# A change to a kernel

A Trainium2 kernel in raw Bass. Each change is traced through the code before it is run; then its result is given, and at the end why.

## The inputs

From the reference program:

~~~python
kernel_name = 'mk_adj_resnorm_d1_adj_r2_350559'
_drawn_inputs = setup_inputs
def setup_inputs(seed: int=0):
    np.random.seed(seed)
    _w = jnp.asarray
    def _rec_inputs():
        import jax
        import jax.numpy as jnp
        _gk = jax.random.key(seed)
        x = -0.006082 + 1.001 * jax.random.normal(jax.random.fold_in(_gk, 1), (32, 256, 64), jnp.float32)
        _a = jax.random.bernoulli(jax.random.fold_in(_gk, 2), 0.0078125, (32, 256, 256))
        _a = jnp.logical_or(_a, jnp.swapaxes(_a, -1, -2))
        _a = jnp.logical_or(_a, jnp.eye(256, dtype=bool))
        _af = _a.astype(jnp.float32)
        _af = _af * jax.random.uniform(jax.random.fold_in(_gk, 3), (32, 256, 256), jnp.float32, 0.05, 4.42607)
        adj = _af
        return (x, adj)
    x, adj = _rec_inputs()
    def _L0_gnn_setup():
        import jax, jax.numpy as jnp
        import numpy as np
        key = jax.random.key(seed)
        ks = jax.random.split(key, 6)
        B, N, F, H, O = (2, 256, 64, 192, 64)
        x = jax.random.normal(ks[0], (B, N, F), dtype=jnp.float32)
        adj = jax.random.normal(ks[1], (B, N, N), dtype=jnp.float32)
        W1 = jax.random.normal(ks[2], (2 * F, H), dtype=jnp.float32) * (1.0 / np.sqrt(2 * F))
        b1 = jax.random.normal(ks[3], (H,), dtype=jnp.float32) * 0.02
        W2 = jax.random.normal(ks[4], (H, O), dtype=jnp.float32) * (1.0 / np.sqrt(H))
        b2 = jax.random.normal(ks[5], (O,), dtype=jnp.float32) * 0.02
        return {'x': x, 'adj': adj, 'W1': W1, 'b1': b1, 'W2': W2, 'b2': b2}
    _L0_gnn_all = _L0_gnn_setup()
    _L0_gnn_in = {k: v for k, v in _L0_gnn_all.items() if k in ('W1', 'b1', 'W2', 'b2')}
    del _L0_gnn_all
    return {'x': x, 'adj': adj, 'L0_gnn_W1': _L0_gnn_in['W1'], 'L0_gnn_b1': _L0_gnn_in['b1'], 'L0_gnn_W2': _L0_gnn_in['W2'], 'L0_gnn_b2': _L0_gnn_in['b2']}
def setup_inputs(seed=0):
    import zlib
    import numpy as np
    out = dict(_drawn_inputs(seed))
    spreads = {}
    factors = {'L0_gnn_b1': 3.735}
    for name, (base, spread) in spreads.items():
        noise = np.random.default_rng([zlib.crc32(name.encode()), seed]).standard_normal(out[name].shape)
        drawn = base * np.exp(spread * noise) if base else spread * noise
        out[name] = jnp.asarray(drawn.astype(out[name].dtype))
    for name, factor in factors.items():
        out[name] = (out[name] * factor).astype(out[name].dtype)
    return out
~~~

## The kernel

This version passes the check below. Parts that the changes do not touch are left out, as marked.

~~~python
from contextlib import ExitStack
import numpy as np
import concourse.bass as bass
from concourse import mybir
ALU = mybir.AluOpType
ACT = mybir.ActivationFunctionType
F32 = mybir.dt.float32
BF16 = mybir.dt.bfloat16
F16 = mybir.dt.float16
I32 = mybir.dt.int32
AX = mybir.AxisListType
GRAPHS, N, F, H, O = 32, 256, 64, 192, 64
EPS = 1e-5
P = 128
NT = N // P
PAIRS = GRAPHS // 2
HT = H - P
TILES = 2 * NT
X_CHUNKS = 4
# ... lines 20 to 28 left out
BIG_SLOTS = len(CAPS) - NSMALL
def slots_given(rank):
    return sum(c > rank for c in CAPS)
UNITS = [
# ... lines 33 to 44 left out
NU = len(UNITS)
BANKS = 3
# ... lines 47 to 55 left out
NHOT = BIG_SLOTS + 1
GENERAL_STEPS = 7
CONSTS = {}
def constants():
    p = np.arange(P)[:, None]
    node = np.arange(TILES * P)[None, :] % N
    parts = dict(
        ident=np.eye(P),
# ... lines 64 to 68 left out
        before=(p < np.arange(P)[None, :]) + MARK * np.eye(P),
# ... lines 70 to 74 left out
    at = 0
    for name, a in parts.items():
        CONSTS[name] = (at, a.shape[1])
        at += a.shape[1]
    return np.ascontiguousarray(np.concatenate(list(parts.values()), axis=1).astype(np.float32))
class Pair:
    def __init__(self, i, offset, general=False):
        base = PAIRS if general else 0
        self.n = 2 * i + (offset + base)
        self.half = i + (offset + base) // 2
        self.side = offset % 2
        self.data = 2 * i + offset
        self.general = general
# ... lines 88 to 97 stand in the diff
    out_v = out.rearrange("(g two) (t p) f -> g p (two t) f", two=2, p=P)
    xT_v = xT.rearrange("f (g n) -> g f n", n=2 * N)
    with ExitStack() as ctx:
        def sb(name, shape, dt=F32):
            return ctx.enter_context(nc.sbuf_tensor(name, shape, dt))
        def bank(name):
            return ctx.enter_context(nc.psum_tensor(name, [P, 512], F32))
        def sem(name):
            return ctx.enter_context(nc.semaphore(name))
# ... lines 107 to 109 left out
        def const(name):
            at, n = CONSTS[name]
            return cst[:, at:at + n]
        ident = sb("ident", [P, P], BF16)
# ... lines 114 to 116 left out
        before = sb("before", [P, P], BF16)
# ... lines 118 to 128 left out
        ones32 = sb("ones32", [P, P])
        x_all = sb("x_all", [P, X_CHUNKS, GRAPHS * N * F // P // X_CHUNKS])
        x_max = sb("x_max", [P, X_CHUNKS])
        x_max1 = sb("x_max1", [P, 1])
        x_top = sb("x_top", [1, 1])
        w_abs = sb("w_abs", [F, H])
# ... lines 135 to 178 left out
        y_sb = sb("y_sb", [P, TILES, O])
        z = sb("z", [P, TILES, O])
        stats = sb("stats", [P, TILES, 6])
        apart, within, across = sb("apart", [P, TILES]), sb("within", [P, TILES]), sb("across", [P, TILES])
        mean = sb("mean", [P, TILES])
# ... lines 184 to 189 stand in the diff
        by = bank("by")
        ring = [bank(f"ring{i}") for i in range(BANKS)]
        consts_loaded, weights_loaded = sem("consts_loaded"), sem("weights_loaded")
        consts_ready, weights_ready = sem("consts_ready"), sem("weights_ready")
        x_all_loaded = [sem(f"x_all_loaded{c}") for c in range(X_CHUNKS)]
        scale_step = sem("scale_step")
        w_sums_ready, x_turned, x_top_spread = sem("w_sums_ready"), sem("x_turned"), sem("x_top_spread")
# ... lines 197 to 199 left out
        stored = [sem(f"stored{s}") for s in range(2)]
# ... lines 201 to 211 left out
        over_ready = sem("over_ready")
# ... lines 213 to 217 left out
        u_ready, u_copied = sem("u_ready"), sem("u_copied")
        v_ready, vh_ready = sem("v_ready"), sem("vh_ready")
        vl_ready = sem("vl_ready")
# ... lines 221 to 226 left out
        permT_ready, permT_copied = sem("permT_ready"), sem("permT_copied")
        y_ready, y_copied = sem("y_ready"), sem("y_copied")
# ... lines 229 to 234 stand in the diff
        general_step = sem("general_step")
        block = ctx.enter_context(nc.Block())
        def general_loop(eng, body, after=None):
            eng.wait_ge(over_all, 1)
            needed = eng.value_load(over_int[0:1, 0:1], min_val=0, max_val=GRAPHS * N * N)
            with eng.If(needed > 0):
                with eng.Fori(0, PAIRS // 2) as i:
                    for side in range(2):
                        pair = Pair(i, side, general=True)
                        eng.wait_ge(normed, pair.n)
                        body(pair)
# ... lines 246 to 248 left out
        def _(eng):
            eng.dma_start(cst[:, :], consts[:, :]).then_inc(consts_loaded, 16)
            def load_adj(pair):
                if not pair.general and pair.follows(2):
                    eng.wait_ge(masks_ready, pair.n - 1)
                eng.dma_start(adj_sb[pair.side][:, :, :], adj_v[pair.data]).then_inc(adj_loaded[pair.side], 16)
            def load_xT(pair):
                if not pair.general and pair.follows(2):
                    eng.wait_ge(v_ready, 2 * (pair.n - 1))
                eng.dma_start(xT_sb[pair.side][:, :], xT_v[pair.data]).then_inc(xT_loaded[pair.side], 16)
            def load_x(pair):
                if not pair.general and pair.follows(2):
                    eng.wait_ge(xb_ready, pair.n - 1)
                eng.dma_start(x_sb[pair.side][:, :, :], x_v[pair.data]).then_inc(x_loaded[pair.side], 16)
# ... lines 263 to 275 stand in the diff
            eng.dma_start(w1b[:, :], w1[F:2 * F, :]).then_inc(weights_loaded, 16)
            for half in range(2):
                rows = slice(half * HT, half * HT + HT)
                eng.dma_start(b1t[rows, :], b1[P:H].rearrange("(h one) -> h one", one=1)).then_inc(weights_loaded, 16)
                eng.dma_start(w2t[rows, half, :], w2[P:H, :]).then_inc(weights_loaded, 16)
            eng.dma_start(b1m[:, :], b1[0:P].rearrange("(h one) -> h one", one=1)).then_inc(weights_loaded, 16)
            eng.dma_start(w2m[:, :], w2[0:P, :]).then_inc(weights_loaded, 16)
            eng.dma_start(b2b[:, :], b2.rearrange("(one o) -> one o", one=1).broadcast_to([P, O])
                          ).then_inc(weights_loaded, 16)
# ... lines 285 to 302 stand in the diff
                load_adj(pair)
                load_xT(pair)
                load_x(pair)
                store(pair)
            def all_stored():
                for side in range(2):
                    eng.wait_ge(stored[side], 16 * PAIRS)
            general_loop(eng, general, all_stored)
        @block.gpsimd
        def _(eng):
            def split_x(pair):
                eng.wait_ge(xh_ready, pair.n + 1)
                if pair.follows(1):
                    eng.wait_ge(xm_ready, pair.n)
                eng.tensor_tensor(xr[:, :, :], x_sb[pair.side][:, :, :], xh[:, :, :],
                                  ALU.subtract).then_inc(xr_ready, 1)
                eng.wait_ge(xm_ready, pair.n + 1)
                eng.wait_ge(xr_ready, pair.n + 1)
                eng.tensor_tensor(xl[:, :, :], xr[:, :, :], xm[:, :, :], ALU.subtract).then_inc(xl_ready, 1)
            def residual(pair):
                eng.wait_ge(degrees_ready, TILES * (pair.n + 1))
                eng.tensor_tensor(db[:, :, :], deg[pair.side][:, :].unsqueeze(2).broadcast_to([P, TILES, F]),
                                  b2b[:, :].unsqueeze(1).broadcast_to([P, TILES, F]), ALU.mult).then_inc(db_ready, 1)
                eng.wait_ge(db_ready, pair.n + 1)
                if pair.follows(2):
                    eng.wait_ge(z_added, pair.n - 1)
                eng.tensor_tensor(xb[pair.side][:, :, :], db[:, :, :], x_sb[pair.side][:, :, :],
                                  ALU.add).then_inc(xb_ready, 1)
            def count_over(pair):
# ... lines 332 to 352 stand in the diff
            for to, name in ((ident, "ident"), (signs, "signs"), (tie_row, "tie_row"), (neg_given, "neg_given"),
                             (before, "before"), (small_marks, "small_marks")):
                eng.copy(to[:, :], const(name)).then_inc(consts_ready, 1)
            def degrees(pair):
                eng.wait_ge(masks_ready, pair.n + 1)
                if pair.follows(2):
                    eng.wait_ge(xb_ready, pair.n - 1)
                for c in range(TILES):
                    eng.activation(junk[:, c, :], mask[pair.side][:, c, :], ACT.Copy,
                                   accum_out=deg[pair.side][:, c:c + 1]).then_inc(degrees_ready, 1)
            def ranks(pair):
# ... lines 364 to 366 left out
                for c in range(TILES):
                    g = c // NT
                    last = eng.activation(junk2[:, c, :], bx0[:, g * N:g * N + N], ACT.Sign,
                                          bias=neg_key[:, c:c + 1], accum_out=rank[:, c:c + 1])
                last.then_inc(ranks_ready, 1)
            def high_x(pair):
                eng.wait_ge(x_loaded[pair.side], 16 * (pair.half + 1))
                if pair.follows(1):
                    eng.wait_ge(xs_ready, pair.n)
                eng.copy(xh[:, :, :], x_sb[pair.side][:, :, :]).then_inc(xh_ready, 1)
            def middle_x(pair):
                eng.wait_ge(xr_ready, pair.n + 1)
                eng.copy(xm[:, :, :], xr[:, :, :]).then_inc(xm_ready, 1)
            def copy_maskT(pair):
                for g, b in enumerate((bx1, bx2)):
                    eng.wait_ge(maskT_ready, 2 * pair.n + g + 1)
                    if pair.follows(1):
                        eng.wait_ge(slots_ready, 2 * (pair.n - 1) + g + 1)
                    eng.copy(maskT[:, g * NT:g * NT + NT, :].rearrange("p t r -> p (t r)"),
                             b[:, :]).then_inc(maskT_copied, 1)
            def copy_slots(pair):
                if not pair.general and pair.follows(1):
                    eng.wait_ge(hot_ready, NHOT * pair.n)
                for g, b in enumerate((bx0, bx1)):
                    eng.wait_ge(slots_ready, 2 * pair.n + g + 1)
                    eng.copy(slotT[:, g * NT:g * NT + NT, :].rearrange("p t r -> p (t r)"),
                             b[:, :]).then_inc(slots_copied, 1)
            def look_over(pair):
                eng.wait_ge(excess_ready, pair.n + 1)
                eng.wait_ge(over_added, pair.n + 1)
                eng.activation(excess_junk[:, :], bx3[0:1, :], ACT.Relu, accum_out=over[:, :]).then_inc(over_ready, 1)
            def copy_xs(pair):
                eng.wait_ge(xs_ready, pair.n + 1)
                if pair.follows(1):
                    eng.wait_ge(u_ready, 2 * pair.n)
                eng.copy(xs[:, :], bx2[0:F, :]).then_inc(xs_copied, 1)
            def copy_u(pair):
# ... lines 404 to 411 left out
            def high_v(pair, g):
                eng.wait_ge(v_ready, 2 * pair.n + g + 1)
                if not pair.general and pair.follows(2):
                    eng.wait_ge(gathered, NU * (pair.n - 1))
                b = (bx2, bx1)[g]
                eng.copy(vh[pair.side][:, g * NT:g * NT + NT, :].rearrange("p t h -> p (t h)"),
                         b[:, 0:NT * H]).then_inc(vh_ready, 1)
            def copy_permT(pair):
                eng.wait_ge(permT_ready, pair.n + 1)
                if pair.follows(1):
                    eng.wait_ge(z_ready, pair.n)
                eng.copy(permT[:, :, :].rearrange("p t n -> p (t n)"), bx3[:, :].bitcast(BF16)).then_inc(permT_copied, 1)
            def copy_y(pair):
                eng.wait_ge(y_ready, pair.n + 1)
                if pair.follows(1):
# ... lines 427 to 482 stand in the diff
                    eng.wait_ge(u_copied, 2 * pair.n)
                for c in range(TILES):
                    eng.matmul(bx0[:, c * P:c * P + P], deg16[pair.side][:, c:c + 1].to_broadcast([P, P]),
                               ident[:, :], start=True, stop=False)
                    last = eng.matmul(bx0[:, c * P:c * P + P], ones[0:1, :], tie_row[0:1, c * P:c * P + P],
                                      start=False, stop=True)
# ... lines 489 to 495 stand in the diff
                            last = eng.matmul(b[:, k * N:k * N + N], mask[pair.side][:, g * NT + t, k * P:k * P + P],
# ... lines 497 to 508 stand in the diff
                                          deg16[pair.side][:, g * NT + t:g * NT + t + 1].to_broadcast([P, P]),
                                          perm[pair.side][:, g * NT + t, :], start=(t == 0),
                                          stop=(pair.general and t == NT - 1))
                    if not pair.general:
                        last = eng.matmul(bx3[:, g * N:g * N + N], ones[0:1, :], neg_given[0:1, g * N:g * N + N],
                                          start=False, stop=True)
                last.then_inc(excess_ready, 1)
            def number_slots(pair):
                for g, b in enumerate((bx0, bx1)):
                    eng.wait_ge(maskT_copied, 2 * pair.n + g + 1)
                    eng.matmul(b[:, 0:N], before[:, :], maskT[:, g * NT, :], start=True, stop=True)
                    eng.matmul(b[:, N:2 * N], ones[:, :], maskT[:, g * NT, :], start=True, stop=False)
                    eng.matmul(b[:, N:2 * N], before[:, :], maskT[:, g * NT + 1, :], start=False,
                               stop=True).then_inc(slots_ready, 1)
            def sort_x(pair):
# ... lines 524 to 526 left out
                for g in range(2):
                    for s, (t, part) in enumerate(steps):
                        last = eng.matmul(bx2[0:F, g * N:g * N + N], part[:, g * NT + t, :],
                                          perm[pair.side][:, g * NT + t, :], start=(s == 0),
# ... lines 531 to 536 stand in the diff
                for g in range(2):
                    last = eng.matmul(bx1[g * HT:g * HT + HT, 0:N], w1ab[:, P:H], xs[:, g * N:g * N + N],
                                      start=True, stop=True, skip_group_check=True)
# ... lines 540 to 549 stand in the diff
                                      w1n[0:F, :], start=True, stop=True)
                last.then_inc(v_ready, 1)
            def turn_perm(pair, next_started=True):
                eng.wait_ge(perm_ready, pair.n + 1)
                eng.wait_ge(sums_started, 3 * (pair.n + (2 if next_started else 1)))
                if not pair.general:
                    eng.wait_ge(over_ready, pair.n + (2 if next_started else 1))
                to = bx3[:, :].bitcast(BF16)
                for g in range(2):
                    for r in range(NT):
                        for t in range(NT):
                            at = (g * NT + r) * N + t * P
                            last = eng.transpose(to[:, at:at + P], perm[pair.side][:, g * NT + t, r * P:r * P + P],
                                                 ident[:, :])
                last.then_inc(permT_ready, 1)
            def project(pair):
# ... lines 566 to 571 left out
                for g in range(2):
                    for r in range(NT):
# ... lines 574 to 576 left out
                        last = eng.matmul(to, st[pair.side][:, cols], w2ts[:, g, :], start=False, stop=True)
                last.then_inc(y_ready, 1)
            def unsort_y(pair):
                eng.wait_ge(y_copied, pair.n + 1)
                eng.wait_ge(permT_copied, pair.n + 1)
                for g in range(2):
                    for t in range(NT):
                        at = TILES * O + (g * NT + t) * O
                        for r in range(NT):
                            last = eng.matmul(by[:, at:at + O], permT[:, g * NT + r, t * P:t * P + P],
                                              y_sb[:, g * NT + r, :], start=(r == 0), stop=(r == NT - 1))
                last.then_inc(z_ready, 1)
            def gather_into(side, b, tile, selection, n):
                steps = [(k, part) for k in range(NT) for part in (vh, vl)]
                if tile == "main":
                    for g in range(2):
                        for s, (k, part) in enumerate(steps):
                            last = eng.matmul(b[:, g * n:g * n + n], part[side][:, g * NT + k, 0:P],
                                              selection(g * NT + k), start=(s == 0), stop=(s == len(steps) - 1))
                else:
                    for s, (k, part) in enumerate(steps):
                        for g in range(2):
                            last = eng.matmul(b[g * HT:g * HT + HT, 0:n], part[side][:, g * NT + k, P:H],
# ... lines 600 to 602 left out
            def gather(pair, unit):
                tile, s0, s1, _ = UNITS[unit]
                c0, n = unit_cols(unit)
                if unit == 0:
                    eng.wait_ge(vl_ready, 2 * (pair.n + 1))
                eng.wait_ge(hot_ready, NHOT * pair.n + min(s1, NHOT))
                if unit >= BANKS:
                    eng.wait_ge(shifted, NSHIFT * pair.n + SHIFTS_BEFORE[unit - BANKS + 1])
                else:
                    before_it = max(u for u in range(NU) if u % BANKS == unit)
                    if pair.follows(1):
                        eng.wait_ge(shifted, NSHIFT * (pair.n - 1) + SHIFTS_BEFORE[before_it + 1])
# ... lines 615 to 673 stand in the diff
                    eng.wait_ge(general_hot, pair.data * N + s + 1)
                    gather_into(pair.side, ring[0], "main", lambda c: hot[0][:, c, 0:N], N)
                    gather_into(pair.side, ring[1], "tail", lambda c: hot[0][:, c, 0:N], N
                                ).then_inc(general_gathered, 1)
                project(pair)
                turn_perm(pair, next_started=False)
                unsort_y(pair)
            general_loop(eng, general)
        @block.vector
        def _(eng):
            eng.memset(over_sum[:, :], 0.0).then_inc(over_added, 1)
            for half in range(2):
# ... lines 686 to 690 left out
            def masks(pair):
                eng.wait_ge(adj_loaded[pair.side], 16 * (pair.half + 1))
                if pair.follows(2):
                    eng.wait_ge(excess_ready, pair.n - 1)
                eng.tensor_scalar(mask[pair.side][:, :, :], adj_sb[pair.side][:, :, :], 0.0, None,
                                  ALU.is_gt).then_inc(masks_ready, 1)
            def degree_keys(pair):
                eng.wait_ge(degrees_ready, TILES * (pair.n + 1))
                eng.tensor_copy(deg16[pair.side][:, :], deg[pair.side][:, :]).then_inc(degrees_copied, 1)
                if pair.follows(1):
                    eng.wait_ge(ranks_ready, pair.n)
                eng.scalar_tensor_tensor(out=neg_key[:, :], in0=deg[pair.side][:, :], scalar=-1.0,
                                         in1=const("neg_tie_col"), op0=ALU.mult,
                                         op1=ALU.add).then_inc(degrees_copied, 1)
            def permutation(pair):
                eng.wait_ge(ranks_ready, pair.n + 1)
                if pair.follows(2):
                    eng.wait_ge(permT_ready, pair.n - 1)
                for c in range(TILES):
                    last = eng.tensor_scalar(perm[pair.side][:, c, :], signs[:, :], rank[:, c:c + 1], None,
                                             ALU.is_equal)
                last.then_inc(perm_ready, 1)
            def scale_weights():
# ... lines 714 to 737 left out
                eng.tensor_scalar(down[:, :], power[:, :].bitcast(F32), 2.0 ** (1 - TOP), None,
                                  ALU.mult).then_inc(scale_step, 1)
                eng.tensor_tensor(w1s[:, :], w1a[:, :], w1b[:, :], ALU.add).then_inc(scale_step, 1)
                eng.wait_ge(scale_step, X_CHUNKS + 10)
                up = up_bits[:, :].bitcast(F32)
                eng.tensor_scalar(w1n[:, :], w1b[:, :], up[0:F, :], -1.0, ALU.mult, ALU.mult
                                  ).then_inc(weights_ready, 1)
                eng.tensor_scalar(w1ab[:, :], w1s[:, :], up[0:F, :], None, ALU.mult).then_inc(weights_ready, 1)
                eng.tensor_scalar(b1ms[:, :], b1m[:, :], up, None, ALU.mult).then_inc(weights_ready, 1)
                eng.tensor_scalar(b1ts[:, :], b1t[:, :], up, None, ALU.mult).then_inc(weights_ready, 1)
                eng.wait_ge(weights_ready, 2)
                eng.tensor_scalar(w2ms[:, :], w2m[:, :], down[:, 0:1], None, ALU.mult).then_inc(weights_ready, 1)
                eng.tensor_scalar(w2ts[:, :, :], w2t[:, :, :], down[:, 0:1], None, ALU.mult).then_inc(weights_ready, 1)
# ... lines 751 to 756 stand in the diff
                if pair.general:
# ... lines 758 to 760 left out
                eng.scalar_tensor_tensor(out=sm[side][:, :, :].rearrange("p g r -> p (g r)"),
                                         in0=um[side][:, :, :].rearrange("p g r -> p (g r)"), scalar=0.0,
                                         in1=bx3[:, :], op0=ALU.max, op1=ALU.mult).then_inc(sums_started, 1)
# ... lines 764 to 768 left out
            def rest_v(pair, g):
                eng.wait_ge(vh_ready, 2 * pair.n + g + 1)
                if not pair.general and pair.follows(2):
                    eng.wait_ge(gathered, NU * (pair.n - 1))
                c = slice(g * NT, g * NT + NT)
                eng.tensor_tensor(vl[pair.side][:, c, :].rearrange("p t h -> p (t h)"), (bx2, bx1)[g][:, 0:NT * H],
                                  vh[pair.side][:, c, :].rearrange("p t h -> p (t h)"),
                                  ALU.subtract).then_inc(vl_ready, 1)
            def selections(pair, first, last):
# ... lines 778 to 794 left out
            def views(pair, unit, segment, b, start=0):
                tile, s0, _, _ = UNITS[unit]
                _, n = unit_cols(unit)
                first, slots = segment
# ... lines 799 to 817 left out
            def add(pair, unit):
# ... lines 819 to 826 left out
                for first, slots in UNITS[unit][3]:
# ... lines 828 to 848 left out
                    eng.tensor_reduce(part, turned, AX.X, ALU.add).then_inc(reduced, 1)
                    eng.wait_ge(reduced, 2 * pair.n + k + 1)
                    if done or pair.follows(1):
                        eng.wait_ge(added, NADD * pair.n + done)
                    eng.tensor_tensor(to, to, part, ALU.add).then_inc(added, 1)
                    done += 1
            def normalise(pair):
# ... lines 856 to 861 stand in the diff
                eng.wait_ge(z_added, pair.n + 1)
                for c in range(TILES):
                    eng.bn_stats(stats[:, c, :], z[:, c, :]).then_inc(stats_ready, 1)
# ... lines 865 to 958 stand in the diff
                tail = tmp[1][:, 0:N]
                with eng.Fori(0, N) as s:
                    number = pair.data * N + s
                    done = number * GENERAL_STEPS
                    mark = const("marks")[:, bass.ds(s, 1)]
                    slot = const("iota")[:, bass.ds(s, 1)]
# ... lines 965 to 972 left out
                    eng.scalar_tensor_tensor(out=tmp[0][:, :], in0=bx3[:, :], scalar=slot, in1=tmp[0][:, :],
                                             op0=ALU.is_gt, op1=ALU.mult).then_inc(general_step, 1)
                    for g in range(2):
                        rows = slice(g * HT, g * HT + HT)
                        eng.scalar_tensor_tensor(out=tail[rows, :], in0=bx3[rows, g * N:g * N + N],
                                                 scalar=slot[rows, :], in1=tail[rows, :],
                                                 op0=ALU.is_gt, op1=ALU.mult).then_inc(general_step, 1)
                    eng.wait_ge(general_step, done + 5)
                    eng.scalar_tensor_tensor(out=sf, in0=tmp[0][:, :], scalar=0.0, in1=sf,
                                             op0=ALU.max, op1=ALU.add).then_inc(general_step, 1)
                    eng.scalar_tensor_tensor(out=st[side][:, :], in0=tail, scalar=0.0, in1=st[side][:, :],
                                             op0=ALU.max, op1=ALU.add).then_inc(general_step, 1)
# ... lines 985 to 991 stand in the diff
    from concourse.bass_utils import run_bass_kernel_spmd
    nc = bacc.Bacc("TRN2", target_bir_lowering=False, num_devices=1)
    x = np.ascontiguousarray(inputs["x"])
    arrays = {
        "x": x,
        "xT": np.ascontiguousarray(x.reshape(GRAPHS * N, F).T),
# ... lines 998 to 1009 left out
~~~

## The check

Each version is built for the chip and then run in the instruction-level simulator with its race detector on. The run must end, and the outputs must be finite and agree with the reference within bounds. A version can fail by a data race, a semaphore race, a deadlock, NaN or inf, wrong values, a read of memory that it has not written, or a refusal by the build. The simulator fills memory that was never written with NaN and refuses most reads of bytes that still belong to an earlier tile.

## Change 1, to the kernel above

~~~diff
--- before.py
+++ after.py
@@ -88,10 +88,8 @@
         self.i, self.offset = i, offset
     def follows(self, k):
         return not isinstance(self.n, int) or self.n >= k
-    def next(self):
-        return Pair(self.i, self.offset + 1, self.general)
-    def prev(self):
-        return Pair(self.i, self.offset - 1, self.general)
+    def at(self, distance):
+        return Pair(self.i, self.offset + distance, self.general)
 def build(nc, x, xT, adj, w1, b1, w2, b2, consts, out):
     x_v = x.rearrange("(g two) (t p) f -> g p (two t) f", two=2, p=P)
     adj_v = adj.rearrange("(g two) (t p) k -> g p (two t) k", two=2, p=P)
@@ -184,6 +182,7 @@
         spread = sb("spread", [P, TILES])
         std = sb("std", [P, TILES])
         rstd = sb("rstd", [P, TILES])
+        centred = sb("centred", [P, TILES, O])
         idle = sb("idle", [P, 1])
         o_sb = both("o_sb", [P, TILES, O])
         bx0, bx1, bx2, bx3 = (bank(f"bx{i}") for i in range(4))
@@ -229,6 +228,7 @@
         z_ready, z_added = sem("z_ready"), sem("z_added")
         stats_ready, moments_ready = sem("stats_ready"), sem("moments_ready")
         std_ready, rstd_ready = sem("std_ready"), sem("rstd_ready")
+        mean_ready, centred_ready = sem("mean_ready"), sem("centred_ready")
         normed = sem("normed")
         over_all = sem("over_all")
         general_hot, general_gathered = sem("general_hot"), sem("general_gathered")
@@ -263,13 +263,12 @@
             def store(pair):
                 eng.wait_ge(normed, pair.n + 1)
                 eng.dma_start(out_v[pair.data], o_sb[pair.side][:, :, :]).then_inc(stored[pair.side], 16)
-            def body(pair, first=False, ahead=True):
-                if ahead:
-                    load_adj(pair.next().next())
-                    load_xT(pair.next().next())
-                    load_x(pair.next().next())
+            def body(pair, first=False):
+                load_adj(pair)
+                load_xT(pair.at(-1))
+                load_x(pair)
                 if not first:
-                    store(pair.prev())
+                    store(pair.at(-4))
             load_adj(Pair(0, 0))
             load_x(Pair(0, 0))
             eng.dma_start(w1a[:, :], w1[0:F, :]).then_inc(weights_loaded, 16)
@@ -285,18 +284,19 @@
             x_all_v = x.rearrange("g n f -> (g n f)").rearrange("(p c m) -> p c m", p=P, c=X_CHUNKS)
             for c in range(X_CHUNKS):
                 eng.dma_start(x_all[:, c, :], x_all_v[:, c, :]).then_inc(x_all_loaded[c], 16)
+            load_adj(Pair(0, 1))
+            load_x(Pair(0, 1))
             load_xT(Pair(0, 0))
-            load_adj(Pair(0, 1))
+            load_adj(Pair(0, 2))
             load_xT(Pair(0, 1))
-            load_x(Pair(0, 1))
-            body(Pair(0, 0), first=True)
-            body(Pair(0, 1))
-            with eng.Fori(1, (PAIRS - 2) // 2) as i:
+            load_x(Pair(0, 2))
+            body(Pair(0, 3), first=True)
+            with eng.Fori(2, PAIRS // 2) as i:
                 body(Pair(i, 0))
                 body(Pair(i, 1))
-            body(Pair(0, PAIRS - 2), ahead=False)
-            body(Pair(0, PAIRS - 1), ahead=False)
-            store(Pair(0, PAIRS - 1))
+            load_xT(Pair(0, PAIRS - 1))
+            for left in range(4, 0, -1):
+                store(Pair(0, PAIRS - left))
             for side in range(2):
                 eng.wait_ge(stored[side], 16 * (PAIRS // 2))
             def general(pair):
@@ -332,21 +332,46 @@
                 eng.wait_ge(over_ready, pair.n + 1)
                 eng.wait_ge(over_added, pair.n + 1)
                 eng.tensor_tensor(over_sum[:, :], over_sum[:, :], over[:, :], ALU.add).then_inc(over_added, 1)
-            def prepare(pair):
-                split_x(pair)
-                residual(pair)
-                if not pair.general:
-                    count_over(pair)
+            def scale(pair):
+                eng.wait_ge(mean_ready, pair.n + 1)
+                if pair.follows(1):
+                    eng.wait_ge(normed, pair.n)
+                eng.tensor_tensor(centred[:, :, :], z[:, :, :],
+                                  mean[:, :].unsqueeze(2).broadcast_to([P, TILES, O]), ALU.subtract
+                                  ).then_inc(centred_ready, 1)
+                eng.wait_ge(rstd_ready, pair.n + 1)
+                eng.wait_ge(centred_ready, pair.n + 1)
+                if pair.follows(2):
+                    eng.wait_ge(stored[pair.side], 16 * pair.half)
+                eng.tensor_tensor(o_sb[pair.side][:, :, :], centred[:, :, :],
+                                  rstd[:, :].unsqueeze(2).broadcast_to([P, TILES, O]), ALU.mult).then_inc(normed, 1)
+            def body(pair, order=True, prepare=True, finish=True):
+                if prepare:
+                    residual(pair.at(1))
+                if finish:
+                    scale(pair.at(-1))
+                if order:
+                    split_x(pair.at(2))
+                if prepare and not pair.general:
+                    count_over(pair.at(1))
             eng.wait_ge(weights_loaded, 16 * 9)
-            eng.wait_ge(consts_ready, 7)
-            prepare(Pair(0, 0))
-            prepare(Pair(0, 1))
-            with eng.Fori(1, PAIRS // 2) as i:
-                prepare(Pair(i, 0))
-                prepare(Pair(i, 1))
+            body(Pair(0, -2), prepare=False, finish=False)
+            body(Pair(0, -1), finish=False)
+            body(Pair(0, 0), finish=False)
+            body(Pair(0, 1))
+            with eng.Fori(1, PAIRS // 2 - 1) as i:
+                body(Pair(i, 0))
+                body(Pair(i, 1))
+            body(Pair(0, PAIRS - 2), order=False)
+            body(Pair(0, PAIRS - 1), order=False, prepare=False)
+            body(Pair(0, PAIRS), order=False, prepare=False)
             eng.wait_ge(over_added, PAIRS + 1)
             eng.tensor_copy(over_int[:, :], over_sum[:, :]).then_inc(over_all, 1)
-            general_loop(eng, prepare)
+            def general(pair):
+                body(pair.at(-2), prepare=False, finish=False)
+                body(pair.at(-1), order=False, finish=False)
+                body(pair.at(1), order=False, prepare=False)
+            general_loop(eng, general)
         @block.scalar
         def _(eng):
             eng.wait_ge(consts_loaded, 16)
@@ -427,56 +452,62 @@
                     eng.wait_ge(z_ready, pair.n)
                 eng.copy(y_sb[:, :, :].rearrange("p t o -> p (t o)"), by[:, 0:TILES * O]).then_inc(y_copied, 1)
             def deviation(pair):
-                eng.wait_ge(moments_ready, 5 * (pair.n + 1))
+                eng.wait_ge(moments_ready, 4 * (pair.n + 1))
                 if pair.follows(1):
                     eng.wait_ge(rstd_ready, pair.n)
                 eng.activation(std[:, :], spread[:, :], ACT.Sqrt, scale=1.0 / O,
                                bias=const("eps")).then_inc(std_ready, 1)
-            def body(pair, prepare=True, finish=True):
-                new, old = pair.next(), pair.prev()
+            def body(pair, order=True, prepare=True, turn=True, finish=True):
+                new, old, second = pair.at(1), pair.at(-1), pair.at(2)
+                if prepare:
+                    copy_maskT(new)
+                    if not pair.general:
+                        look_over(new)
                 if finish:
-                    copy_permT(old)
+                    copy_y(old)
+                if prepare:
+                    copy_xs(new)
+                    copy_slots(new)
+                    copy_u(new)
+                if finish:
+                    deviation(old)
+                if order:
+                    degrees(second)
                 if prepare:
                     high_v(new, 0)
                     high_v(new, 1)
-                    high_x(new)
-                    degrees(new)
-                    middle_x(new)
-                if finish:
-                    copy_y(old)
-                if prepare:
-                    ranks(new)
-                    copy_maskT(new)
-                if finish:
-                    deviation(old)
-                if prepare:
-                    copy_slots(new)
-                    if not pair.general:
-                        look_over(new)
-                    copy_xs(new)
-                    copy_u(new)
-            body(Pair(0, -1), finish=False)
+                if turn:
+                    copy_permT(pair)
+                if order:
+                    high_x(second)
+                    ranks(second)
+                    middle_x(second)
+            body(Pair(0, -2), prepare=False, turn=False, finish=False)
+            body(Pair(0, -1), turn=False, finish=False)
             body(Pair(0, 0), finish=False)
             body(Pair(0, 1))
             with eng.Fori(1, PAIRS // 2 - 1) as i:
                 body(Pair(i, 0))
                 body(Pair(i, 1))
-            body(Pair(0, PAIRS - 2))
-            body(Pair(0, PAIRS - 1), prepare=False)
-            body(Pair(0, PAIRS), prepare=False)
+            body(Pair(0, PAIRS - 2), order=False)
+            body(Pair(0, PAIRS - 1), order=False, prepare=False)
+            body(Pair(0, PAIRS), order=False, prepare=False, turn=False)
             def general(pair):
-                body(pair.prev(), finish=False)
-                body(pair.next(), prepare=False)
+                body(pair.at(-2), prepare=False, turn=False, finish=False)
+                body(pair.at(-1), order=False, turn=False, finish=False)
+                body(pair, order=False, prepare=False, finish=False)
+                body(pair.at(1), order=False, prepare=False, turn=False)
             general_loop(eng, general)
         @block.tensor
         def _(eng):
             eng.wait_ge(consts_ready, 7)
-            eng.wait_ge(scale_step, X_CHUNKS + 1)
-            eng.matmul(ring[0][:, 0:H], ones32[0:F, :], w_abs[:, :], start=True, stop=True).then_inc(w_sums_ready, 1)
-            eng.wait_ge(scale_step, X_CHUNKS + 2)
-            eng.matmul(ring[1][0:1, 0:P], x_max1[:, :], const("ident"), start=True, stop=True).then_inc(x_turned, 1)
-            eng.wait_ge(scale_step, X_CHUNKS + 4)
-            eng.matmul(ring[2][:, 0:1], ones32[0:1, :], x_top[:, :], start=True, stop=True).then_inc(x_top_spread, 1)
+            def spread_bounds():
+                eng.wait_ge(scale_step, X_CHUNKS + 1)
+                eng.matmul(ring[0][:, 0:H], ones32[0:F, :], w_abs[:, :], start=True, stop=True).then_inc(w_sums_ready, 1)
+                eng.wait_ge(scale_step, X_CHUNKS + 2)
+                eng.matmul(ring[1][0:1, 0:P], x_max1[:, :], const("ident"), start=True, stop=True).then_inc(x_turned, 1)
+                eng.wait_ge(scale_step, X_CHUNKS + 4)
+                eng.matmul(ring[2][:, 0:1], ones32[0:1, :], x_top[:, :], start=True, stop=True).then_inc(x_top_spread, 1)
             def keys(pair):
                 eng.wait_ge(degrees_copied, 2 * (pair.n + 1))
                 if pair.follows(1):
@@ -489,7 +520,8 @@
                 last.then_inc(keys_ready, 1)
             def turn_masks(pair):
                 eng.wait_ge(perm_ready, pair.n + 1)
-                eng.wait_ge(vl_ready, 2 * (pair.n + 1))
+                if pair.follows(1):
+                    eng.wait_ge(vl_ready, 2 * pair.n)
                 for g, b in enumerate((bx1, bx2)):
                     for k in range(NT):
                         for t in range(NT):
@@ -497,12 +529,8 @@
                                               perm[pair.side][:, g * NT + t, :], start=(t == 0), stop=(t == NT - 1))
                     last.then_inc(maskT_ready, 1)
             def excesses(pair):
-                if pair.general:
-                    if pair.follows(1):
-                        eng.wait_ge(permT_copied, pair.n)
-                else:
-                    if pair.follows(2):
-                        eng.wait_ge(permT_copied, pair.n - 1)
+                if pair.follows(1):
+                    eng.wait_ge(permT_copied, pair.n)
                 for g in range(2):
                     for t in range(NT):
                         last = eng.matmul(bx3[:, g * N:g * N + N],
@@ -531,6 +559,8 @@
                                           stop=(s == len(steps) - 1))
                 last.then_inc(xs_ready, 1)
             def hidden_u(pair):
+                if not pair.follows(1):
+                    eng.wait_ge(weights_ready, 9)
                 eng.wait_ge(xs_copied, pair.n + 1)
                 eng.wait_ge(slots_copied, 2 * pair.n + 2)
                 eng.matmul(bx0[:, :], w1ab[:, 0:P], xs[:, :], start=True, stop=True).then_inc(u_ready, 1)
@@ -540,10 +570,8 @@
                 last.then_inc(u_ready, 1)
             def hidden_v(pair, g):
                 eng.wait_ge(xT_loaded[pair.side], 16 * (pair.half + 1))
-                if not pair.follows(1):
-                    eng.wait_ge(weights_ready, 9)
-                if pair.follows(1):
-                    eng.wait_ge(u_copied, 2 * pair.n)
+                if g == 1:
+                    eng.wait_ge(u_copied, 2 * (pair.n + 1))
                 b = (bx2, bx1)[g]
                 for t in range(NT):
                     last = eng.matmul(b[:, t * H:t * H + H], xT_sb[pair.side][:, (g * NT + t) * P:(g * NT + t + 1) * P],
@@ -615,59 +643,61 @@
                 b = ring[unit % BANKS]
                 gather_into(pair.side, b, tile, lambda c: hot[pair.side][:, c, c0:c0 + n], n).then_inc(gathered, 1)
             def prepare_all(pair):
-                hidden_v(pair, 0)
-                hidden_v(pair, 1)
-                keys(pair)
                 turn_masks(pair)
                 excesses(pair)
                 sort_x(pair)
                 number_slots(pair)
+                if not pair.follows(1):
+                    spread_bounds()
                 hidden_u(pair)
-            def body(pair, prepare=True, finish=True):
-                new = pair.next()
-                old = pair.prev()
+                hidden_v(pair, 0)
+                hidden_v(pair, 1)
+            def body(pair, order=True, prepare=True, finish=True):
+                new, old, second = pair.at(1), pair.at(-1), pair.at(2)
                 gather(pair, 0)
-                if finish:
-                    turn_perm(old)
-                if prepare:
-                    hidden_v(new, 0)
-                    hidden_v(new, 1)
                 gather(pair, 1)
+                if prepare:
+                    turn_masks(new)
+                    excesses(new)
                 if finish:
                     project(old)
                 gather(pair, 2)
                 if prepare:
-                    keys(new)
+                    sort_x(new)
+                    number_slots(new)
                 gather(pair, 3)
                 if finish:
                     unsort_y(old)
                 gather(pair, 4)
                 if prepare:
-                    turn_masks(new)
-                    excesses(new)
+                    hidden_u(new)
                 gather(pair, 5)
                 if prepare:
-                    sort_x(new)
-                    number_slots(new)
+                    hidden_v(new, 0)
                 gather(pair, 6)
+                if prepare:
+                    hidden_v(new, 1)
                 gather(pair, 7)
-                if prepare:
-                    hidden_u(new)
-                for unit in range(8, NU):
-                    gather(pair, unit)
+                if order:
+                    keys(second)
+                gather(pair, 8)
+                turn_perm(pair, next_started=prepare)
+                gather(pair, 9)
+                gather(pair, 10)
+            keys(Pair(0, 0))
             prepare_all(Pair(0, 0))
+            keys(Pair(0, 1))
             body(Pair(0, 0), finish=False)
             body(Pair(0, 1))
             with eng.Fori(1, PAIRS // 2 - 1) as i:
                 body(Pair(i, 0))
                 body(Pair(i, 1))
-            body(Pair(0, PAIRS - 2))
-            body(Pair(0, PAIRS - 1), prepare=False)
-            last_pair = Pair(0, PAIRS - 1)
-            turn_perm(last_pair, next_started=False)
-            project(last_pair)
-            unsort_y(last_pair)
+            body(Pair(0, PAIRS - 2), order=False)
+            body(Pair(0, PAIRS - 1), order=False, prepare=False)
+            project(Pair(0, PAIRS - 1))
+            unsort_y(Pair(0, PAIRS - 1))
             def general(pair):
+                keys(pair)
                 prepare_all(pair)
                 with eng.Fori(0, N) as s:
                     eng.wait_ge(vl_ready, 2 * (pair.n + 1))
@@ -751,6 +781,8 @@
             def start_sums(pair):
                 eng.wait_ge(u_copied, 2 * (pair.n + 1))
                 eng.wait_ge(excess_ready, pair.n + 1)
+                if not pair.general:
+                    eng.wait_ge(over_ready, pair.n + 1)
                 if pair.follows(2):
                     eng.wait_ge(y_ready, pair.n - 1)
                 side = pair.side
@@ -856,6 +888,8 @@
                 side = pair.side
                 eng.wait_ge(z_ready, pair.n + 1)
                 eng.wait_ge(xb_ready, pair.n + 1)
+                if pair.follows(1):
+                    eng.wait_ge(centred_ready, pair.n)
                 zf = z[:, :, :].rearrange("p t o -> p (t o)")
                 eng.tensor_tensor(zf, by[:, TILES * O:2 * TILES * O],
                                   xb[side][:, :, :].rearrange("p t f -> p (t f)"), ALU.add).then_inc(z_added, 1)
@@ -865,94 +899,94 @@
                 eng.wait_ge(stats_ready, TILES * (pair.n + 1))
                 eng.tensor_tensor(apart[:, :], stats[:, :, 1], stats[:, :, 4], ALU.subtract).then_inc(moments_ready, 1)
                 eng.tensor_tensor(within[:, :], stats[:, :, 2], stats[:, :, 5], ALU.add).then_inc(moments_ready, 1)
-                eng.wait_ge(moments_ready, 5 * pair.n + 1)
+                eng.wait_ge(moments_ready, 4 * pair.n + 1)
                 eng.scalar_tensor_tensor(out=mean[:, :], in0=apart[:, :], scalar=-0.5, in1=stats[:, :, 1],
-                                         op0=ALU.mult, op1=ALU.add).then_inc(moments_ready, 1)
+                                         op0=ALU.mult, op1=ALU.add).then_inc(mean_ready, 1)
                 eng.scalar_tensor_tensor(out=across[:, :], in0=apart[:, :], scalar=O / 4.0, in1=apart[:, :],
                                          op0=ALU.mult, op1=ALU.mult).then_inc(moments_ready, 1)
-                eng.wait_ge(moments_ready, 5 * pair.n + 4)
+                eng.wait_ge(moments_ready, 4 * pair.n + 3)
                 eng.tensor_tensor(spread[:, :], within[:, :], across[:, :], ALU.add).then_inc(moments_ready, 1)
-            def scale(pair):
-                side = pair.side
+            def inverse_deviation(pair):
                 eng.wait_ge(std_ready, pair.n + 1)
+                if pair.follows(1):
+                    eng.wait_ge(normed, pair.n)
                 eng.reciprocal(rstd[:, :], std[:, :]).then_inc(rstd_ready, 1)
-                eng.wait_ge(rstd_ready, pair.n + 1)
-                if pair.follows(2):
-                    eng.wait_ge(stored[side], 16 * pair.half)
-                for c in range(TILES):
-                    last = eng.tensor_scalar(o_sb[side][:, c, :], z[:, c, :], mean[:, c:c + 1], rstd[:, c:c + 1],
-                                             ALU.subtract, ALU.mult)
-                last.then_inc(normed, 1)
+            def order_nodes(pair):
+                masks(pair)
+                degree_keys(pair)
             def prepare_all(pair):
-                masks(pair)
+                permutation(pair)
                 if not pair.follows(1):
                     scale_weights()
+                start_sums(pair)
                 rest_v(pair, 0)
                 rest_v(pair, 1)
-                degree_keys(pair)
-                permutation(pair)
-                start_sums(pair)
                 if not pair.general:
                     selections(pair, 0, NHOT)
-            def body(pair, prepare=True, finish=True):
-                new = pair.next()
-                old = pair.prev()
+            def body(pair, order=True, prepare=True, finish=True):
+                new, old, second = pair.at(1), pair.at(-1), pair.at(2)
+                if prepare:
+                    permutation(new)
                 shift(pair, 0)
-                if prepare:
-                    masks(new)
                 shift(pair, 1)
                 add(pair, 0)
-                if prepare:
-                    rest_v(new, 0)
-                    rest_v(new, 1)
+                if order:
+                    masks(second)
                 shift(pair, 2)
                 add(pair, 1)
-                if prepare:
-                    degree_keys(new)
                 shift(pair, 3)
                 add(pair, 2)
                 shift(pair, 4)
-                if prepare:
-                    permutation(new)
                 add(pair, 3)
                 if finish:
                     normalise(old)
                 shift(pair, 5)
+                if order:
+                    degree_keys(second)
                 add(pair, 4)
+                if prepare:
+                    start_sums(new)
                 shift(pair, 6)
                 add(pair, 5)
                 if finish:
-                    scale(old)
+                    inverse_deviation(old)
+                if prepare:
+                    selections(new, 0, 2)
                 shift(pair, 7)
                 add(pair, 6)
                 if prepare:
-                    selections(new, 0, 2)
+                    rest_v(new, 0)
+                    selections(new, 2, 3)
                 shift(pair, 8)
                 add(pair, 7)
                 if prepare:
-                    start_sums(new)
-                    selections(new, 2, 4)
+                    rest_v(new, 1)
+                    selections(new, 3, 5)
                 shift(pair, 9)
                 add(pair, 8)
                 if prepare:
-                    selections(new, 4, 7)
+                    selections(new, 5, 8)
                 shift(pair, 10)
                 add(pair, 9)
                 if prepare:
-                    selections(new, 7, NHOT)
+                    selections(new, 8, NHOT)
                 add(pair, 10)
+            order_nodes(Pair(0, 0))
+            masks(Pair(0, 1))
             prepare_all(Pair(0, 0))
+            degree_keys(Pair(0, 1))
             body(Pair(0, 0), finish=False)
             body(Pair(0, 1))
             with eng.Fori(1, PAIRS // 2 - 1) as i:
                 body(Pair(i, 0))
                 body(Pair(i, 1))
-            body(Pair(0, PAIRS - 2))
-            body(Pair(0, PAIRS - 1), prepare=False)
+            body(Pair(0, PAIRS - 2), order=False)
+            body(Pair(0, PAIRS - 1), order=False, prepare=False)
             normalise(Pair(0, PAIRS - 1))
-            scale(Pair(0, PAIRS - 1))
+            inverse_deviation(Pair(0, PAIRS - 1))
             def general(pair):
                 side = pair.side
+                order_nodes(pair)
                 prepare_all(pair)
                 sf = sm[side][:, :, :].rearrange("p g r -> p (g r)")
                 uf = um[side][:, :, :].rearrange("p g r -> p (g r)")
@@ -985,7 +1019,7 @@
                     eng.wait_ge(general_step, done + GENERAL_STEPS)
                     eng.tensor_copy(idle[:, :], std[:, 0:1])
                 normalise(pair)
-                scale(pair)
+                inverse_deviation(pair)
             general_loop(eng, general)
 def kernel(**inputs):
     import concourse.bacc as bacc
~~~

### Trace

1. The hunks in order.
 - `Pair`: `next`/`prev` become `at(distance)`.
 - New SBUF buffer `centred` [P, TILES, O] and new semaphores `mean_ready`, `centred_ready`.
 - Sync queue: loads of `adj_sb`, `xT_sb`, `x_sb` and stores of `o_sb` are re-paced (`body`, prologue, epilogue).
 - GpSimd: gains `scale` (`centred`, then `o_sb`); `body` interleaves `residual`, `scale`, `split_x`, `count_over`.
 - Scalar: `deviation` counts 4 moments per pair; `body` is reordered with stages order/prepare/turn/finish.
 - Tensor: `spread_bounds` is moved; the waits of `turn_masks`, `excesses` (bx3), `hidden_u` and `hidden_v` change; `body` is reordered, with `turn_perm` now for `pair` itself.
 - Vector: `start_sums` gains an `over_ready` wait; `normalise` gains a `centred_ready` wait; `scale` becomes `inverse_deviation`; `body` is reordered.

2. `Pair.at`. `Pair(i, 0).at(-1)` has offset -1, so side is `-1 % 2` = 1, half is `i - 1`, data is `2 * i - 1`. `at(-4)` keeps side 0 and moves half by -2. These are the right slots.

3. Sync queue. The prologue loads adj 0, 1, 2; x 0, 1, 2; xT 0, 1. `body(Pair(0, 3), first=True)` loads adj 3, xT 2, x 3. The loop i = 2..7 covers pairs 4..15: xT 3..14 and stores 0..11. The tail loads xT 15 and stores 12..15, so each item appears once. Does x slot 0 get overwritten early? `load_x` of pair 2 waits `xb_ready` >= 1, and GpSimd issues `split_x(0)`, with its `xr_ready` wait, before `residual(0)`. `wait_ge(xb_ready, pair.n - 1)` closes it.

4. Space and new operands. `centred` is TILES * O * 4 = 4 * 64 * 4 = 1024 bytes per partition, a small growth. GpSimd's `scale` reads `z`, `mean`, `rstd`, `centred`, all made by `sb`, so no PSUM operand reaches that engine. `mean` is written before `mean_ready` rises, and `z` is complete by then because the vector's statistics follow `wait_ge(z_added, pair.n + 1)`.

5. Moments count. Per pair `moments_ready` now rises for apart, within, across, spread: 4. The waits are `4 * pair.n + 1` and `4 * pair.n + 3`, and `deviation` waits `4 * (pair.n + 1)`. The value 4n + 3 needs apart, within and across, so the count agrees.

6. Start of the run, pair 0. Vector runs `order_nodes(Pair(0, 0))`, with `masks(0)` raising `masks_ready` to 1; Scalar's `body(Pair(0, -2), ...)` runs `degrees(0)`, `high_x(0)`, `ranks(0)`, `middle_x(0)`; GpSimd's first body runs `split_x(0)`; Tensor runs `keys(0)`. Vector then runs `permutation(0)` before `scale_weights()`, so `turn_masks(0)` can go on without the weights. `excesses(0)` has n = 0, `follows(1)` is false, and it waits for no `permT_copied`. Tensor reaches `spread_bounds()` after `number_slots(0)`, which needs Scalar's `copy_maskT(0)`; Scalar runs that first in `body(Pair(0, -1), ...)`. No cycle shows here: the scale steps then let `hidden_u(0)` pass `wait_ge(weights_ready, 9)`.

7. Banks for pair 0 to pair 1. `hidden_v(0, 0)` overwrites bx2 after `hidden_u` waited `xs_copied`; `hidden_v(0, 1)` overwrites bx1 after `wait_ge(u_copied, 2 * (pair.n + 1))`. `turn_masks(1)` overwrites bx1 and bx2 after `wait_ge(vl_ready, 2 * pair.n)` = 2, when both halves have been read. bx0: `keys(1)` waits `u_copied` >= 2. These close.

8. bx3. Its users are `excesses` (read by `look_over` and `start_sums`) and `turn_perm` (read by `copy_permT`). The new wait is `if pair.follows(1): eng.wait_ge(permT_copied, pair.n)`. The only increment printed is in `copy_permT`: `.then_inc(permT_copied, 1)`, one per pair, and it first waits `eng.wait_ge(permT_ready, pair.n + 1)`. `permT_ready` rises only at the end of `turn_perm`. Question: is `turn_perm` of pair n - 1 issued on the tensor queue before `excesses` of pair n?

9. Tensor queue, first trip, `body(Pair(0, 0), finish=False)`. new is pair 1. The order is `gather(pair, 0)`, `gather(pair, 1)`, `turn_masks(new)`, `excesses(new)`, and only after `gather(pair, 8)` comes `turn_perm(pair, next_started=prepare)`. No earlier line calls `turn_perm`: `prepare_all(Pair(0, 0))` has none, and `keys` has none. So at `excesses(1)` the value of `permT_ready` is 0. `excesses(1)` has n = 1, `follows(1)` is true, and it waits `permT_copied` >= 1.

10. Can anyone else raise `permT_copied` to 1? Scalar's `body(Pair(0, -2))` and `body(Pair(0, -1))` have `turn=False`. In `body(Pair(0, 0))` Scalar meets `look_over(1)` first, which waits `excess_ready` >= 2, raised by `excesses(1)` itself. Past that, `copy_permT(0)` would need `permT_ready` >= 1, from `turn_perm(0)`, which stands behind the blocked wait in the same tensor instruction stream. The Trainium skill describes TensorE reordering only as pulling LDWEIGHTS ahead of in-flight MATMULs, with the MATMULs in program order, so nothing carries `turn_perm(0)` past that wait.

11. The intended order shows the same from the other side: `turn_perm(0, next_started=True)` waits `sums_started` >= 3 * 2 = 6, which needs `start_sums(1)`, which waits `excess_ready` >= 2. So `turn_perm(0)` needs `excesses(1)` and `excesses(1)` needs `turn_perm(0)`: a cycle in the semaphores even without queue order. The removed line for ordinary pairs waited `permT_copied` >= n - 1 from n = 2, which for pair 1 was no wait. The new condition fits only the general path, where `turn_perm(pair, next_started=False)` ends each pair.

12. Does the run reach that point, or does another fault come first? `gather(0, 0)` and `gather(0, 1)` need `vl_ready` >= 2 and `hot_ready` from `selections(0, 0, NHOT)`, all in Vector's `prepare_all(0)`. `keys(1)` needs `degrees_copied` >= 4: `masks(1)` precedes `prepare_all(0)`, Scalar runs `degrees(1)` before `high_v(0, 0)`, and `degree_keys(1)` follows. `turn_masks(1)` needs `perm_ready` >= 2, and `ranks(1)` has `keys(1)` behind it. The body of `selections` and the waits at the top of `ranks` are left out, but a stall there would be a hang as well.

13. Remaining places. `over` is guarded by `wait_ge(over_added, pair.n + 1)` before `look_over` rewrites it, and `mean` and `z` by `wait_ge(centred_ready, pair.n)` before the next `normalise`. `o_sb` waits `stored[pair.side]` at 16 * half, with one DMA in flight per side. No data race was found in the part that executes before the block.

14. Weighing. One fault is certain on every schedule: the tensor engine stops at `excesses(1)` in its first body, waiting for a `permT_copied` that only its own later `turn_perm(0)` can bring about. Scalar then stops at `look_over(1)`, Vector at `start_sums(1)` if not before, and the stores wait on `normed`. The forecast is a deadlock.

Verdict before the run: it deadlocks (chance of passing: 2 in 100).

### Result

The version deadlocked.

~~~text
DeadlockException: Deadlock detected!
simulate(): machine quiescent with 34 timeline(s) still parked — deadlock:
  core 0 I-1097: parked on SemWait { wait: SyncWait { sync_type: semaphore, id: 154, ant_name: Some("permT_copied"), wait_mode: sem_ge_imm, wait_value: Some(1), wait_reg: None }, receive_overhead_ns: 29 }
  core 0 I-259: parked on SemWait { wait: SyncWait { sync_type: semaphore, id: 135, ant_name: Some("xh_ready"), wait_mode: sem_ge_imm, wait_value: Some(3), wait_reg: None }, receive_overhead_ns: 8 }
  core 0 I-2739: parked on SemWait { wait: SyncWait { sync_type: semaphore, id: 148, ant_name: Some("gathered"), wait_mode: sem_ge_imm, wait_va
~~~

## Trying a fix

Steps 9 to 11 found it: I-1097's `permT_copied` >= 1 is `excesses(1)`, ahead of `turn_perm(0)`. I-259 (`xh_ready` >= 3) is `split_x(2)`, downstream; the message is cut at `gathered`. Ordinary pairs need n - 1 from n = 2; general pairs keep n.

~~~diff
--- before.py
+++ after.py
@@ -530,6 +530,10 @@
                     last.then_inc(maskT_ready, 1)
             def excesses(pair):
-                if pair.follows(1):
-                    eng.wait_ge(permT_copied, pair.n)
+                if pair.general:
+                    if pair.follows(1):
+                        eng.wait_ge(permT_copied, pair.n)
+                else:
+                    if pair.follows(2):
+                        eng.wait_ge(permT_copied, pair.n - 1)
                 for g in range(2):
                     for t in range(NT):
~~~

`excesses(1)` now passes, and `excesses(n + 1)` waits only for the copy of `turn_perm(n - 1)`, issued one body earlier. `turn_perm(n)` still waits for `start_sums` and `look_over` of n + 1, so bx3 stays ordered. No count or space changes. The printed queues, followed through the next bodies and the general path, show no second cycle; a race or stall resting on left-out waits is the remaining risk. Chance of passing: 87 in 100.

The patched version passed the check.

The pass confirms that pair 1 needed no copy and that no further fault stood behind it in the simulator; the patched version was not run on a chip. The patch cures the cycle with the count that ordinary pairs had before change 1, so it adds no order and gives up nothing of the re-staging. The try's "No count or space changes" holds for the increments only: the number that the wait asks for goes from n to n - 1 for ordinary pairs.

## Why change 1 failed

A wait must not need an increment that itself depends on work behind that wait; this is semaphore arithmetic in the code. Here Scalar makes the increment, in `copy_permT(0)`, but that copy needs `turn_perm(0)`, which stands behind the wait in the tensor queue and also needs `excesses(1)` through `sums_started`, so issuing it earlier would not have helped. Before change 1, `eng.wait_ge(permT_copied, pair.n - 1)` from n = 2 kept ordinary pairs within that rule. A chip would hang as well: engines run their own streams and meet only through semaphores, as the Trainium skill's architecture page states. Not run there.

The trace in hindsight. The forecast was right, and by the real cause. Steps 8 to 11 decided it. Step 13's "with one DMA in flight per side" holds: each store waits `normed`, and `scale` raises it only after waiting for the earlier stores of that side. Step 14 is wrong on one side point, "the stores wait on `normed`": the first store stands in `body` of pair 4 behind `load_xT` of pair 3, which waits `v_ready` >= 4, and `hidden_v` of pair 1 is behind the blocked `excesses(1)`, so the sync queue never reaches a store. Step 8's list of readers of bx3 also leaves out Vector's general loop, which reads `bx3[:, :]`; and in the general path `unsort_y(pair)`, not the `turn_perm` that step 11 names, ends each pair. None of these points touches the cause. The result settles step 12's doubt: the run did get past the first gathers and `turn_masks(1)`, although `selections` and the top of `ranks` are left out. Step 13's checks of the reuse of `over`, `mean`, `z` and `o_sb` remain unproved by the failing run; the patched version's pass supports them, and step 7's bank checks, in the simulator only.

To carry over. When a software pipeline is re-staged so that a buffer's release moves in its queue, or the count of a wait on it is changed, recount each wait on that release for every pair, the first included: nothing that the needed increment depends on, in this queue or through another engine, may itself come after the wait.
